# A change to a kernel

A Trainium2 kernel in raw Bass. Each change is traced through the code before it is run; then its result is given, and at the end why.

## The inputs

The reference program's inputs, by name, type and shape:

~~~text
L0_attn_x: float32 [16, 256, 256]
L0_attn_nu_log: float32 [32]
L0_attn_theta_log: float32 [32]
L0_attn_B_re: float32 [32, 256]
L0_attn_B_im: float32 [32, 256]
L0_attn_C_re: float32 [256, 32]
L0_attn_C_im: float32 [256, 32]
L0_attn_D: float32 [256]
L0_ffn_proj1: float32 [1024, 256]
L0_ffn_proj1_bias: float32 [1024]
L0_ffn_proj2: float32 [256, 1024]
L0_ffn_proj2_bias: float32 [256]
L0_ffn_gate_w: float32 [256, 8]
L1_attn_Wq: float32 [256, 3072]
L1_attn_Wkv_a: float32 [256, 128]
L1_attn_kv_norm_w: float32 [64]
L1_attn_Wkv_b: float32 [64, 4096]
L1_attn_Wo: float32 [2048, 256]
L1_ffn_base_w: float32 [256, 256]
L1_ffn_base_b: float32 [256]
L1_ffn_router_w: float32 [8, 256]
L1_ffn_router_b: float32 [8]
L1_ffn_lora_A: float32 [8, 256, 16]
L1_ffn_lora_B: float32 [8, 16, 256]
~~~

## The kernel

This version passes the check below. Parts that the changes do not touch are left out, as marked.

~~~python
import math
from contextlib import ExitStack
import numpy as np
import concourse.bass as bass
from concourse import mybir
F32 = mybir.dt.float32
F32R = mybir.dt.float32r
I32 = mybir.dt.int32
ALU = mybir.AluOpType
ACT = mybir.ActivationFunctionType
AX = mybir.AxisListType
NB = 16
T = 256
D = 256
NH = 16
NT = NB * T // 128
NC = NB // 2
LN_EPS = 1e-5
RMS_EPS = 1.1920928955078125e-07
SCALE = 1.0 / float(np.sqrt(192))
# ... lines 21 to 32 left out
EARLY = 224
# ... lines 34 to 38 left out
LAST_Q_AT = {2: (1, 2), 3: (3, 0), 6: (5, 7), 7: (6,), 9: (4,)}
Q0_AT = {}
LAST_LORA, LAST_SUM, LAST_SPREAD = 152, 153, 149
# ... lines 42 to 51 stand in the diff
    *[f"x{c}" for c in range(NC)], "x0b", "ident", "const", "nuth", *[f"wu{i}" for i in range(4)], "b1",
    "wd0", "wd1", "bt", "ct", "vec", "wqr",
    "wn0", "wn1", "wm", "wo0", "wo1", "tr", "out0", "out1", "c0", "c1",
    *[f"d{i}" for i in range(3)],
    "tx", "f1", "f2", "bu", "y", "wn_t", "wo_t", "ty", "mi_t", "tk", "tm", "q", "lo", "s", "pv", "o",
# ... lines 57 to 65 stand in the diff
        self.e = e
        self.sems = sems
        self.reached = {}
    def wait_ge(self, name, value):
        if value > self.reached.get(name, 0):
            self.e.wait_ge(self.sems[name], value)
            self.reached[name] = value
# ... lines 73 to 82 left out
def tiles(n):
    kind = unit(n)[1]
    if kind == "T":
        at = [(q, EARLY * e + 64 * q) for e in range(2) for q in range(3)]
    else:
        at = [(6, 0), (7, 256)] if kind == "W" else [(3, 0), (4, 128), (5, 320)]
# ... lines 89 to 134 left out
def build(nc, x, consts, rows, vecs, w1t, w2t, b1c, bt, ct, nuth, wqn, wkbt, wqr, wkva, wvbt, wo,
          baset, lorab, loraa, routert, out):
    ctx = ExitStack()
    with ctx:
        SEM = {name: ctx.enter_context(nc.semaphore(name)) for name in SEMAPHORES}
        def sb(name, shape, dt=F32, where=ctx):
            return where.enter_context(nc.sbuf_tensor(name, shape, dt))
        X = sb("X", [128, NT, D])
# ... lines 143 to 152 left out
        wq_hi = sb("wq_hi", [128, 2, NH // 2, 256], F32R)
# ... lines 154 to 159 left out
        st1 = sb("st1", [128, 4, 6])
        mv1 = sb("mv1", [128, 4, 2])
        rs1 = sb("rs1", [128, 6, 4])
        ri1 = sb("ri1", [128, 4], I32)
        l0 = ExitStack()
        stage = [sb(f"stage{i}", [128, 2048], F32, l0) for i in range(3)]
        stk = sb("stk", [128, 2, 512], F32, l0)
# ... lines 167 to 188 left out
        xn = [sb(f"xn{i}", [128, 4, D], F32, l0) for i in range(3)]
        z0 = sb("z0", [128, 4, D], F32, l0)
        th0 = sb("th0", [128, 4, D], F32, l0)
        par = sb("par", [128, 64], F32, l0)
        pari = sb("pari", [128, 4], I32, l0)
        trig = sb("trig", [128, 16, 16], F32, l0)
        st0 = sb("st0", [128, 4, 6], F32, l0)
        mv0 = sb("mv0", [128, 4, 2], F32, l0)
        rs0 = sb("rs0", [128, 5, 4], F32, l0)
        ri0 = sb("ri0", [128, 4], I32, l0)
# ... lines 199 to 203 left out
        yn = [sb(f"yn{i}", [128, 2, D], F32, l1) for i in range(2)]
        ML = sb("ML", [128, 2, 264], F32, l1)
# ... lines 206 to 209 left out
        kr = sb("kr", [128, 4, 2, 32], F32, l1)
# ... lines 211 to 233 left out
        z1 = spare[2]
# ... lines 235 to 238 left out
        tbank, fbank, obank, ubank, wbank = bank[0], (bank[1], bank[2]), (bank[4], bank[3], bank[6]), bank[5], bank[7]
# ... lines 240 to 252 left out
        def freed_by(kind, i):
# ... lines 254 to 260 left out
            return {"o": [("ob", i + 1)], "ty": [("yth", i + 1), ("ytl", i + 1)], "mi": [("mi", i + 1)],
                    "tk": [("kt", i + 1)], "tm": [("mt", i + 1), ("mtl", i + 1)], "lo": [("z1", i + 1)]}[kind]
        st3 = stage[0][:, :].rearrange("p (k n) -> p k n", k=2)
        st8 = stage[1][:, :].rearrange("p (k n) -> p k n", k=8)
        wrs = stage[2][:, :].rearrange("p (k q n) -> p k q n", k=2, q=NH // 2)
        wms = stage[2][:, 0:1040].rearrange("p (k n) -> p k n", k=2)
        lbs = stage[2][:, 1040:1296]
        bts = stk[:, 0, 0:256].rearrange("p (k n) -> p k n", k=2)
# ... lines 269 to 274 stand in the diff
            return par[:, i:i + n]
        def latent_pair(b, qt, pair):
            at = ring[jplace[("v", 4 * b + 2 * pair)] % RING]
            return PS[:, at:at + 2, :].rearrange("p i (u t) -> p i u t", u=2)[:, :, :, 128 * qt:128 * qt + 128]
        def evacuated(b, qt):
            return 4 * b + max(EVAC.index((qt, pair)) for pair in range(2)) + 1
        def normed_rows(b):
            return xn[2][:, 2 * b:2 * b + 2, :] if b < 2 else yn[b % 2][:, :, :]
        def by_head(t, pair):
            return t[:, 4 * pair:4 * pair + 4, :].rearrange("p (i u) t -> p i u t", i=2)
        def after_weights(w):
            w.wait_ge("wo_t", 4)
            w.wait_ge("wml", 1)
# ... lines 288 to 290 left out
        def after_up(w):
            w.wait_ge("f1", 8 * NC)
        def after_mlp(w):
            w.wait_ge("f1", 8 * NC)
            w.wait_ge("f2", 16 * NC)
            w.wait_ge("hsl", 8 * NC)
            w.wait_ge("hsh", 8 * NC)
            w.wait_ge("bu", NC)
        def after_l0(w):
            after_mlp(w)
            w.wait_ge("xo", 2 * NC)
            w.wait_ge("th0", 2 * NC)
            w.wait_ge("dx", 2 * NC)
# ... lines 304 to 316 left out
        def place(e, w, b, h, heads=range(4)):
# ... lines 318 to 320 left out
            for i in heads:
                for j in range(2):
                    at, to = 64 * (1 - i % 2) + 32 * j, 2 * (i // 2)
# ... lines 324 to 328 left out
        def _(e):
# ... lines 330 to 417 left out
        def _(e):
# ... lines 419 to 427 left out
            def l0_turn(c, k):
                w.wait_ge("xn" if c else "xn0", c + 1)
                w.wait_ge("ident", 16)
                if c:
                    w.wait_ge("xth", 2 * c + k)
                    w.wait_ge("xtl", 2 * c + k)
                for j in range(4):
                    if j == 2:
                        w.wait_ge("xn", c + 1)
                    i = e.transpose(turned_bank(c, k)[:, 128 * j:128 * j + 128],
                                    xn[c % 3][:, j, 128 * k:128 * k + 128], ident)
                i.then_inc(SEM["tx"], 1)
# ... lines 440 to 487 left out
            def l0_y(c, b):
                w.wait_ge("rr", 1)
                w.wait_ge("zz", 2 * c + b + 1)
                w.wait_ge("sy", 2 * c + b)
                for j in range(2):
                    i = e.matmul(ubank[:, 256 * j:256 * j + 256], Z[b][:, 128 * j:128 * j + 128], RR[:, :],
                                 start=True, stop=True)
                i.then_inc(SEM["y"], 1)
            def w_nope(g, k):
                w.wait_ge("kwk", g + 1)
                w.wait_ge("wnh", 2 * g + k)
# ... lines 499 to 506 stand in the diff
                w.wait_ge("wnh", 4)
                w.wait_ge("wnl", 4)
                w.wait_ge("woh", 2 * g + i2)
                w.wait_ge("wol", 2 * g + i2)
                wv = stage[g][:, :].rearrange("p (h d) -> p h d", h=8)
                for j in range(2):
                    for half in range(2):
                        h = 4 * half + 2 * i2 + j
# ... lines 515 to 517 left out
            def free_shared(kind, i):
# ... lines 519 to 524 left out
                elif place < 3:
                    w.wait_ge("gelu", 8 * NC)
                elif place < 5:
                    w.wait_ge("z0", 2 * NC - 2 if place == 3 else 2 * NC - 1)
                else:
                    w.wait_ge("kt", 1)
            def y_ready(b):
                w.wait_ge("yth", b + 1)
                w.wait_ge("ytl", b + 1)
            def l1_turn(b, bk):
                w.wait_ge("yn", b + 1)
# ... lines 536 to 561 left out
            def l1_lora(b):
# ... lines 563 to 575 left out
                for t in range(2):
                    i = three(bk[:, 256 * t:256 * t + 256], MT[:, t, :], MTL[:, t, :], LB[0][:, :], LB[1][:, :],
                              False, True, skip=True)
# ... lines 579 to 597 left out
            def l1_s(n):
                b, kind, half, p = unit(n)
# ... lines 600 to 609 left out
                if kind == "T":
                    at = 0
                    Q = QT[:, both_halves(b), p, :, :, :]
                    for kb in range(3):
# ... lines 614 to 618 left out
                        at = to
# ... lines 620 to 625 left out
            def l1_pv(b, blocks, units):
# ... lines 627 to 634 left out
                for kb in range(end):
                    q = max(first, kb)
                    at = slice(64 * (kb % 2), 64 * (kb % 2) + 64)
# ... lines 638 to 661 left out
            for g in range(L0_STEPS):
                if g == 56:
                    w.wait_ge("woh", 4)
                    w.wait_ge("wol", 4)
# ... lines 666 to 671 left out
                if g == 64:
                    w.wait_ge("mi", 2)
                    l1_tm(0, wbank)
                if g == 66:
                    w.wait_ge("mt", 1)
                    w.wait_ge("mtl", 1)
                    l1_tk(0, wbank)
                if g == 0:
                    l0_first()
                elif g < 8 * NC:
# ... lines 682 to 689 stand in the diff
                    w_nope(0, 1)
                if g == 28:
                    w_nope(1, 0)
# ... lines 693 to 699 left out
                    w_o(1, 0)
                if g == 53:
                    w_o(1, 1)
# ... lines 703 to 709 stand in the diff
                    l0_down((g - 2) // 8, (g - 2) % 8)
                if g == 65:
# ... lines 712 to 719 stand in the diff
            l1_q(0, 5)
            l1_q(0, 7)
            l1_q(0, 2)
# ... lines 723 to 765 left out
        def _(e):
# ... lines 767 to 771 left out
            def w2_high(n):
                sl = slice(2 * n, 2 * n + 2)
                w.wait_ge(f"wd{n // 2}", 16)
                e.activation(w2h[:, sl, :], st8[:, sl, :], ACT.Copy).then_inc(SEM["w2h"], 1)
            def x_high(c, k):
# ... lines 777 to 779 left out
                e.activation(xh[c % 2][:, k, :], turned_bank(c, k)[:, :], ACT.Copy).then_inc(SEM["xth"], 1)
            def l0_gelu(g):
# ... lines 782 to 789 left out
                e.activation(hh[g % 3][:, :], hs[g % 2][:, :], ACT.Copy).then_inc(SEM["hsh"], 1)
            def l0_tanh(c, b):
                sl = slice(2 * b, 2 * b + 2)
                w.wait_ge("z0", 2 * c + b + 1)
                w.wait_ge("x1a", 2 * c + b - 1)
                e.activation(th0[:, sl, :], z0[:, sl, :], ACT.Tanh, scale=0.5).then_inc(SEM["th0"], 1)
            def rotated_tables():
                w.wait_ge("cs", 1)
                w.wait_ge("mag", 1)
                e.activation(tci[:, :], tc, ACT.Copy, scale=col(6)).then_inc(SEM["tab"], 1)
                e.activation(tsi[:, :], tsn, ACT.Copy, scale=col(7)).then_inc(SEM["tab"], 1)
            def b_high():
                w.wait_ge("bt", 16)
                e.activation(bh[:, :, :], bts, ACT.Copy).then_inc(SEM["bh"], 1)
            def m_high():
# ... lines 805 to 815 stand in the diff
                             ACT.Copy, scale=-SCALE).then_inc(SEM["wnh"], 1)
            def o_high(g, i2):
                rows_ = slice(4 * g + 2 * i2, 4 * g + 2 * i2 + 2)
                w.wait_ge("wo_t", 2 * g + i2 + 1)
                w.wait_ge("wmh", 1)
                w.wait_ge("wml", 1)
                w.wait_ge("wm", 80)
                e.activation(woe_hi[:, rows_, :], wbank[:, :].rearrange("p (j d) -> p j d", j=2),
                             ACT.Copy).then_inc(SEM["woh"], 1)
            def y_high(b, bk):
# ... lines 826 to 833 left out
                e.activation(yh[b % 3][:, :, :], bk[:, :].rearrange("p (k n) -> p k n", k=2),
                             ACT.Copy).then_inc(SEM["yth"], 1)
            def misc(b, t, bk):
# ... lines 837 to 840 left out
                w.wait_ge("kvw", b)
                w.wait_ge("kvr", b)
                e.activation(ML[:, t, :], bk[:, 0:264], ACT.Copy).then_inc(SEM["mi"], 1)
# ... lines 844 to 855 left out
            def queries(b, u):
                g = u // 2
                src = jof("q", 8 * b + u)[:, :].rearrange("p (j n c) -> p j n c", j=2, n=8)
# ... lines 859 to 882 left out
            def exps(n):
                M, S = SM[n % 5], st_b[n % 4]
# ... lines 885 to 889 left out
            def latents(b, qt):
# ... lines 891 to 893 left out
                for pair in range(2):
# ... lines 895 to 898 left out
                    e.activation(by_head(oh[qt], pair), latent_pair(b, qt, pair), ACT.Copy).then_inc(SEM["oth"], 1)
            def normed(b):
                w.wait_ge("rs", b + 1 if b > 1 else 1)
# ... lines 902 to 910 left out
                j.then_inc(SEM["yn"], 1)
            def weighed(b):
                w.wait_ge("rs", b + 2)
# ... lines 914 to 920 left out
                for t in range(2):
                    j = e.activation(KV[b % 2][:, t, 0:64], ML[:, t, 0:64], ACT.Copy, scale=rs1[:, 4, t:t + 1])
                j.then_inc(SEM["kvw"], 1)
            e.dma_start(X[:, 0:2, :].rearrange("p a b -> p (a b)"), x[:, 0:2 * D]).then_inc(SEM["x0"], 16)
            w.wait_ge("par", 1)
            e.activation(trig[:, 15, 0:1], tsn[:, 0:1], ACT.Gelu)
            w1_high(0)
# ... lines 928 to 940 stand in the diff
                if g == 59:
                    misc(0, 1, wbank)
                if g == 61:
# ... lines 944 to 950 left out
                if g == 55:
                    y_high(0, wbank)
                if g in (1, 3, 5, 6):
                    w2_high((1, 3, 5, 6).index(g))
                if g == 38:
                    o_high(0, 0)
                if g == 46:
                    o_high(0, 1)
                if g == 51:
# ... lines 960 to 971 stand in the diff
                    normed(1)
                if g == 21:
# ... lines 974 to 1040 left out
        def _(e):
            w = Waits(e, SEM)
            count = {"bn": 0, "ln": 0, "mg": 0, "rot": 0, "bn1": 0, "kv": 0, "gt": 0}
            def took(name, k=1):
                count[name] += k
                w.wait_ge(name, count[name])
            def rsqrt(name, v, eps, t, ti):
                full, y, a, half = t[:, 0, :], t[:, 4, :], t[:, 1, :], t[:, 3, :]
                e.tensor_scalar(half, v, eps, -0.5, ALU.add, ALU.mult).then_inc(SEM[name], 1)
                e.tensor_scalar(full, v, eps, None, ALU.add).then_inc(SEM[name], 1)
                took(name, 2)
                e.tensor_scalar(ti, full.bitcast(I32), -0.5, 1597463007.0, ALU.mult, ALU.add).then_inc(SEM[name], 1)
                took(name)
                src = ti.bitcast(F32)
                yield
                for n in range(3):
                    dst = t[:, 2, :] if n == 0 else full if n == 1 else y
                    e.tensor_tensor(a, src, src, ALU.mult).then_inc(SEM[name], 1)
                    took(name)
                    e.tensor_tensor(a, a, half, ALU.mult).then_inc(SEM[name], 1)
                    took(name)
                    yield
                    e.scalar_tensor_tensor(dst, a, 1.5, src, ALU.add, ALU.mult).then_inc(SEM[name], 1)
                    took(name)
# ... lines 1065 to 1088 stand in the diff
                j.then_inc(SEM["xn"], 1)
            def l0_norm(c):
                l0_stats(c)
                w.wait_ge("bn", count["bn"])
                yield
                yield from rsqrt("ln", mv0[:, :, 1], LN_EPS, rs0, ri0[:, :])
                l0_normed(c)
            def magnitude():
# ... lines 1097 to 1099 left out
                w.wait_ge("nu", 1)
# ... lines 1101 to 1159 left out
                e.tensor_tensor(LB[1][:, :], lbs, LB[0][:, :].bitcast(F32), ALU.subtract).then_inc(SEM["lbl"], 1)
                e.tensor_tensor(wm_lo[:, :, :], wms, wm_hi[:, :, :].bitcast(F32),
                                ALU.subtract).then_inc(SEM["wml"], 1)
            def x_low(c, k):
                w.wait_ge("tx", 2 * c + k + 1)
                w.wait_ge("xth", 2 * c + k + 1)
                w.wait_ge("f1", 8 * (c - 1))
                w.wait_ge("bu", c - 1)
                e.tensor_tensor(xl[c % 2][:, k, :], turned_bank(c, k)[:, :], xh[c % 2][:, k, :].bitcast(F32),
                                ALU.subtract).then_inc(SEM["xtl"], 1)
            def h_low(g):
                w.wait_ge("gelu", g + 1)
                w.wait_ge("hsh", g + 1)
                w.wait_ge("f2", 2 * (g - 2))
                e.tensor_tensor(hl[g % 3][:, :], hs[g % 2][:, :], hh[g % 3][:, :].bitcast(F32),
                                ALU.subtract).then_inc(SEM["hsl"], 1)
            def scan(c):
                w.wait_ge("bu", c + 1)
                w.wait_ge("tab", 2)
                w.wait_ge("mag", 1)
                w.wait_ge("zz", 2 * c)
                w.wait_ge("rot", count["rot"])
                for b in range(2):
                    r, s = slice(64 * b, 64 * b + 64), slice(256 * b, 256 * b + 256)
                    e.tensor_tensor(g1[r, :], ubank[0:64, s], tci[r, :], ALU.mult).then_inc(SEM["rot"], 1)
                    e.tensor_tensor(g2[r, :], ubank[64:128, s], tsi[r, :], ALU.mult).then_inc(SEM["rot"], 1)
                took("rot", 4)
                e.tensor_tensor(g3[:, :], g1[:, :], g2[:, :], ALU.add).then_inc(SEM["rot"], 1)
                took("rot")
                e.tensor_tensor_scan(gs[:, :], par[:, 5:6].broadcast_to([128, T]), g3[:, :], 0.0, ALU.mult,
                                     ALU.add).then_inc(SEM["rot"], 1)
                took("rot")
                for b in range(2):
                    r = slice(64 * b, 64 * b + 64)
                    w.wait_ge("y", 2 * (c - 1) + b + 1)
                    e.tensor_tensor(Z[b][0:64, :], gs[r, :], tc[r, :], ALU.mult)
                    e.tensor_tensor(Z[b][64:128, :], gs[r, :], tsn[r, :], ALU.mult).then_inc(SEM["zz"], 1)
            def skip(c, b):
                s0 = xn[c % 3][:, 2 * b:2 * b + 2, :]
                w.wait_ge("xn", c + 1)
                w.wait_ge("vec", 32)
                w.wait_ge("tx", 2 * c + 2)
                e.tensor_tensor(s0, s0, VEC0[:, OFF_D:OFF_D + D].unsqueeze(1).broadcast_to([128, 2, D]),
                                ALU.mult).then_inc(SEM["dx"], 1)
            def states_out(c, b):
                s0 = xn[c % 3]
                w.wait_ge("y", 2 * c + b + 1)
                w.wait_ge("dx", 2 * c + b + 1)
                e.tensor_tensor(s0[:, 2 * b:2 * b + 2, :], ubank[:, :].rearrange("p (a d) -> p a d", a=2),
                                s0[:, 2 * b:2 * b + 2, :], ALU.add).then_inc(SEM["sy"], 1)
            def l0_sum(c):
                w.wait_ge("f2", 16 * c + 16)
                w.wait_ge("vec", 32)
                w.wait_ge("xo", 2 * c)
                bb = VEC0[:, OFF_B2:OFF_B2 + D].unsqueeze(1).broadcast_to([128, 2, D])
                for b in range(2):
                    e.tensor_tensor(z0[:, 2 * b:2 * b + 2, :],
                                    obank[(2 * c + b) % 3][:, :].rearrange("p (a d) -> p a d", a=2), bb,
                                    ALU.add).then_inc(SEM["z0"], 1)
            def l0_gate(c, b):
                sl = slice(2 * b, 2 * b + 2)
                w.wait_ge("th0", 2 * c + b + 1)
                e.scalar_tensor_tensor(z0[:, sl, :], th0[:, sl, :], 1.0, z0[:, sl, :], ALU.add,
                                       ALU.mult).then_inc(SEM["x1a"], 1)
            def l0_out(c, b):
                s0, sl = xn[c % 3], slice(2 * b, 2 * b + 2)
                xs = slice(4 * c + 2 * b, 4 * c + 2 * b + 2)
                w.wait_ge("x1a", 2 * c + b + 1)
                w.wait_ge("sy", 2 * c + b + 1)
                e.tensor_tensor(s0[:, sl, :], s0[:, sl, :], z0[:, sl, :], ALU.mult).then_inc(SEM["x1b"], 1)
                w.wait_ge("x1b", 2 * c + b + 1)
                e.scalar_tensor_tensor(X[:, xs, :], s0[:, sl, :], 0.5, X[:, xs, :], ALU.mult,
                                       ALU.add).then_inc(SEM["xo"], 1)
            def rope_low(k):
                w.wait_ge("wrh", k + 1)
                e.scalar_tensor_tensor(wq_lo[:, k, :, 128:256], wrs[:, k, :, :], -SCALE,
                                       wq_hi[:, k, :, 128:256].bitcast(F32), ALU.mult,
                                       ALU.subtract).then_inc(SEM["wrl"], 1)
# ... lines 1238 to 1261 left out
            def y_low(b, bk):
# ... lines 1263 to 1271 left out
                e.tensor_tensor(yl[b % 3][:, :, :], bk[:, :].rearrange("p (k n) -> p k n", k=2),
                                yh[b % 3][:, :, :].bitcast(F32), ALU.subtract).then_inc(SEM["ytl"], 1)
            def l1_kv(b):
                cl = ML[:, :, 0:64]
                w.wait_ge("mi", 2 * b + 2)
                e.tensor_tensor(sq[:, :, :], cl, cl, ALU.mult).then_inc(SEM["kv"], 1)
                took("kv")
                w.wait_ge("rs", b + 1 if b else 0)
                e.tensor_reduce(lv[:, 0, :], sq[:, :, :], AX.X, ALU.add).then_inc(SEM["kv"], 1)
                count["kv"] += 1
            def l1_gate(b):
# ... lines 1283 to 1286 left out
                w.wait_ge("fill", 1)
                e.tensor_tensor(LR[:, :, 0, :], ML[:, :, 256:264], rb, ALU.add).then_inc(SEM["gt"], 1)
# ... lines 1289 to 1291 left out
                j.then_inc(SEM["gt"], 1)
                took("gt")
                yield
                e.memset(top[:, :, 2:8], 3e38).then_inc(SEM["gt"], 1)
                took("gt")
                for t in range(2):
                    j = e.match_replace(LR[:, t, 2:4, :], top[:, t, :], LR[:, t, 0:2, :], -BIG)
# ... lines 1299 to 1304 stand in the diff
                for _ in range(GATE_REST):
                    yield
                G = ex[:, :, 0, :]
                w.wait_ge("gx", b + 1)
                e.tensor_tensor(G, G, ex[:, :, 1, :], ALU.subtract).then_inc(SEM["gt"], 1)
                took("gt")
                e.tensor_reduce(lv[:, 5, :], G, AX.X, ALU.add).then_inc(SEM["gt"], 1)
                took("gt")
                yield
# ... lines 1314 to 1326 stand in the diff
                w.wait_ge("lo", b)
                e.tensor_tensor(MTL[:, :, :], bk[:, 0:256].rearrange("p (t n) -> p t n", t=2),
                                MT[:, :, :].bitcast(F32), ALU.subtract).then_inc(SEM["mtl"], 1)
            def gate_sum(b):
                bb = VEC[:, 0:D].rearrange("p (j n) -> p j n", j=2).unsqueeze(1).broadcast_to([128, 2, 2, 128])
# ... lines 1332 to 1334 left out
                w.wait_ge("w1", b)
                e.tensor_tensor(z1[:, :, :].rearrange("p (t j) n -> p t j n", t=2),
                                jof("lo", b)[:, :].rearrange("p (t j n) -> p t j n", t=2, j=2), bb, ALU.add).then_inc(SEM["z1"], 1)
            def weigh(b):
                w.wait_ge("th1", b + 1)
                e.scalar_tensor_tensor(w1b[b % 2][:, :, :], w1b[b % 2][:, :, :], 1.0, z1[:, :, :], ALU.add,
                                       ALU.mult).then_inc(SEM["w1"], 1)
            def turn_queries(b, g):
                r = g_nth[4 * b + g] - 1
                src = jof("q", 8 * b + 2 * g + 1)[:, :].rearrange("p (j n c) -> p j n c", j=2, n=8)
# ... lines 1345 to 1362 left out
            def most(n):
# ... lines 1364 to 1369 left out
                if unit(n)[1] == "T":
                    at = 0
                    for kb in range(3):
# ... lines 1373 to 1375 left out
                        at = to
# ... lines 1377 to 1388 left out
            def turn_weights(n):
                b, kind, h, p = unit(n)
                M = SM[n % 5]
# ... lines 1392 to 1397 left out
                def turn(slot, q, at, k, some=2):
                    src = M[:, at:at + 32 * some * k].rearrange("p (q k c) -> p q k c", q=some, c=32)
# ... lines 1400 to 1414 left out
            def latents_low(b, qt):
                w.wait_ge("pv", b + 1 + (b == NB - 1 and qt))
                for pair in range(2):
                    w.wait_ge("o", 2 * (b - 1) + qt + 1)
                    w.wait_ge("oth", 4 * b + EVAC.index((qt, pair)) + 1)
                    e.tensor_tensor(by_head(ol[qt], pair), latent_pair(b, qt, pair),
                                    by_head(oh[qt], pair).bitcast(F32), ALU.subtract).then_inc(SEM["otl"], 1)
            def gated_out(k):
                w.wait_ge("o", k + 1)
                w.wait_ge("w1", k // 2 + 1)
# ... lines 1425 to 1428 left out
                half = slice(2 * (k % 2), 2 * (k % 2) + 2)
                e.scalar_tensor_tensor(fo[k % 2][:, :].rearrange("p (j n) -> p j n", j=2),
                                       jof("o", k)[:, 0:256].rearrange("p (j n) -> p j n", j=2), 0.5,
                                       w1b[k // 2 % 2][:, half, :], ALU.mult, ALU.mult).then_inc(SEM["ob"], 1)
            def go(thread, steps=1000):
                for _ in range(steps):
                    next(thread, None)
            e.memset(hs[0][:, 0:256], 0.0).then_inc(SEM["zero"], 1)
            go(l0_norm(0))
            w1_low(0)
# ... lines 1439 to 1448 stand in the diff
                if g == 48:
                    l1_norm(0)
                    l1_norm(1)
                if g in (1, 3, 5, 6):
# ... lines 1453 to 1480 stand in the diff
                c, r = divmod(g - 11, 8)
                if r == 0 and 0 <= c < NC:
                    l0_gate(c, 1)
                if g == 2:
                    norm = l0_norm(1)
                go(norm, {2: 1, 3: 4}.get(g, 9))
# ... lines 1487 to 1503 left out
                if g == 5:
                    make = magnitude()
# ... lines 1506 to 1508 left out
                if g == 54:
                    y_low(0, wbank)
# ... lines 1511 to 1513 left out
                    nope_low(0, 1)
                if g == 28:
# ... lines 1516 to 1527 stand in the diff
                    o_low(0, 1)
                if g == 51:
# ... lines 1530 to 1532 left out
            go(gate)
# ... lines 1534 to 1586 left out
        def _(e):
# ... lines 1588 to 1592 left out
                e.tensor_scalar(dst, src, a, b, o1, o2).then_inc(SEM["par"], 1)
# ... lines 1594 to 1597 left out
                e.tensor_tensor(dst, a, b, o).then_inc(SEM["par"], 1)
# ... lines 1599 to 1629 left out
            ODD, EVEN, SUMS, PAIRS = (trig[:, i:i + n, :] for i, n in ((0, 3), (3, 3), (6, 4), (10, 2)))
            q1, q2, q4 = (trig[:, i, :] for i in (12, 13, 14))
            for k in range(7):
                at = SUMS[:, 3, :] if k == 6 else (ODD if k % 2 else EVEN)[:, k // 2, :]
# ... lines 1634 to 1675 left out
            w.wait_ge("par", done[0])
            e.tensor_tensor(CS[:, :, 128:256], CS[:, :, 128:256], G[:, :, 0:128], ALU.add).then_inc(SEM["cs"], 1)
            w.wait_ge("const", 16)
            w.wait_ge("ct", 16)
            e.tensor_scalar(RR[:, :], RR[:, :], sgnc, 1.0, ALU.mult, ALU.mult).then_inc(SEM["rr"], 1)
            def rope_tables():
# ... lines 1682 to 1687 left out
                i.then_inc(SEM["rt"], 1)
            rooted = [0]
            def then(i):
                i.then_inc(SEM["lr"], 1)
# ... lines 1692 to 1704 stand in the diff
                    then(e.tensor_scalar(a, a, 1.5, None, ALU.add))
                    last = e.tensor_tensor(dst, src, a, ALU.mult)
                    if dst is y:
                        last.then_inc(SEM["rl"], 1)
                    else:
                        then(last)
                    src = dst
            krs = [0]
            def weigh_factors(what, g):
                w.wait_ge("vec", 32)
                w.wait_ge(f"w{'n' if what == 'kwk' else 'o'}{g}", 32)
# ... lines 1716 to 1718 left out
            def key_turn(b):
                r = ML[:, :, 64:128].rearrange("p t (j n) -> p t j n", j=2)
                w.wait_ge("mi", 2 * b + 2)
                w.wait_ge("rt", 1)
                w.wait_ge("kvr", b)
                if b == 0:
                    after_weights(w)
                e.tensor_tensor(kr[:, 0:2, :, :], r, rope_c[:, :, :, :], ALU.mult).then_inc(SEM["kr"], 1)
                e.tensor_tensor(kr[:, 2:4, :, :], r, rope_s[:, :, :, :], ALU.mult).then_inc(SEM["kr"], 1)
                krs[0] += 2
                w.wait_ge("kr", krs[0])
                if b == 1:
                    after_up(w)
                elif b:
                    w.wait_ge("tk", b - 1)
                for j in range(2):
# ... lines 1735 to 1740 stand in the diff
                e.tensor_tensor(A[:, 0, 0, :, :], A[:, 0, 0, :, :], A[:, 1, 1, :, :], ALU.subtract)
                e.tensor_tensor(A[:, 0, 1, :, :], A[:, 0, 1, :, :], A[:, 1, 0, :, :], ALU.add).then_inc(SEM["qq"], 1)
            def normalise(n):
                P, S = SM[n % 5], st_b[n % 4]
                w.wait_ge("r", n + 1)
                for j, (_, at) in enumerate(tiles(n)):
                    i = e.tensor_scalar(P[:, at], P[:, at], S[:, 2, j:j + 1], 1.0, ALU.mult, ALU.mult)
                i.then_inc(SEM["n"], 1)
            def clean():
                after_mlp(w)
                for i in range(5):
                    e.memset(SM[i][:, :], 0.0).then_inc(SEM["clean"], 1)
            steps = [0]
            def ended(i):
                i.then_inc(SEM["nw"], 1)
                steps[0] += 1
                w.wait_ge("nw", steps[0])
            def factors(j):
                full, half, a, y = rs1[:, 0, :], rs1[:, 1, :], rs1[:, 2, :], rs1[:, 4, :]
                latents = (lv[:, 0, :], 1.0 / 64, RMS_EPS)
                if j == 0:
                    parts = ((0, mv1[:, :, 1], 1.0, LN_EPS, 4),)
                    w.wait_ge("bn1", 4)
                else:
                    parts = ((0, *latents, 2), (2, mv1[:, 0:2, 1], 1.0, LN_EPS, 2))[:2 if 1 < j <= NB - 2 + 1 else 1]
                    w.wait_ge("kv", 2 * j)
                    w.wait_ge("bn1", 2 * min(j + 1, NB) if j > 1 else 0)
                w.wait_ge("yn", min(j, NB) if j > 1 else 2 * j)
                w.wait_ge("kvw", j - 1)
# ... lines 1770 to 1775 left out
                src = ri1[:, :].bitcast(F32)
                for n in range(3):
# ... lines 1778 to 1786 left out
                    src = dst
                    yield
                at, k = parts[-1][0], parts[-1][4]
# ... lines 1790 to 1793 left out
            def go(thread, k):
                for _ in range(k):
                    next(thread, None)
            def residual(k):
                w.wait_ge("ob", k + 1)
                e.tensor_tensor(fo[k % 2][:, :], fo[k % 2][:, :], X[:, k, :], ALU.add).then_inc(SEM["oc"], 1)
            chain = iter(())
            for g in range(L0_STEPS):
# ... lines 1802 to 1812 left out
                if g == 48:
                    after_weights(w)
                    e.memset(LR[:, :, 1, :], 3e38).then_inc(SEM["fill"], 1)
                if g == 18:
                    weigh_factors("kwk", 0)
                if g == 23:
                    weigh_factors("kwk", 1)
                if g == 37:
                    weigh_factors("kwv", 0)
                if g == 47:
                    weigh_factors("kwv", 1)
                if g == 54:
# ... lines 1825 to 1830 stand in the diff
            for n in range(STEPS):
                b, m = n // UNITS, n % UNITS
                if m == KV_AT and b + 1 < NB:
# ... lines 1834 to 1839 stand in the diff
                c, i = divmod(n - 1, UNITS)
                if 0 <= c < NB - 1:
                    for u in queries_at(c + 1, i):
# ... lines 1843 to 1925 left out
~~~

## The check

Each version is built for the chip and then run in the instruction-level simulator with its race detector on. The run must end, and the outputs must be finite and agree with the reference within bounds. A version can fail by a data race, a semaphore race, a deadlock, NaN or inf, wrong values, a read of memory that it has not written, or a refusal by the build. The simulator fills memory that was never written with NaN and refuses most reads of bytes that still belong to an earlier tile. The race detector takes semaphore waits and drains, with what follows from them, as order. Queue order serves between TensorE's matmuls and transposes, except in the row-tile case below; on another engine it does not order a compute instruction's write after an earlier compute instruction's read, whatever the distance. It also counts as data races, when nothing orders them, two engines on one PSUM bank and 32-partition quadrant, reads included; two matmuls from different row tiles of one tiling mode into one bank and quadrant; and two Pool instructions in which different Q7 cores both read or both write the same 16 partitions, the cores being counted from each operand's start partition. A wait on an engine's compute instruction covers its earlier compute instructions. Most reads of SBUF or PSUM bytes last written under another tensor's name are refused, padding included.

## Change 1, to the kernel above

~~~diff
--- before.py
+++ after.py
@@ -42,10 +42,12 @@
 KV_AT, GATE_AT, SCALE_AT, NORM_AT, YN_AT = 1, 2, 6, 0, 4
 TURN_AT, TM_AT, TK_AT, LORA_AT, MISC_AT = 6, 6, 8, 8, (8, 9)
 GATE_REST = 9
+PRODUCT_AT = 5
 TURN_FIRST = (5, 13, 20, 28, 36, 44, 52)
 BU_AT = (7, 14, 20, 28, 36, 44, 52, 60)
 SCAN_AT = (10, 14, 20, 28, 36, 44, 52, 60)
-Y_AT = ((12, 16, 22, 30, 38, 46, 54, 62), (13, 17, 23, 31, 39, 47, 55, 63))
+Y_AHEAD = {8 * c + 6: c for c in range(2, NC)}
+Y_BEHIND = {12: (0, 0), 13: (0, 1), 16: (1, 0), 17: (1, 1), **{8 * c + 7: (c, 1) for c in range(2, NC)}}
 L0_STEPS = 70
 RING = 6
 SEMAPHORES = (
@@ -57,9 +59,9 @@
     "w1h", "w2h", "bh", "xth", "gelu", "hsh", "th0", "wrh", "wnh", "wmh", "lbh", "woh",
     "yth", "tab", "mi", "kt", "qn", "gx", "mt", "th1", "p", "oth",
     "zero", "w1l", "w2l", "bl", "xtl", "hsl", "bn", "ln", "xn0", "xn", "mg", "mag", "rot", "dx", "zz", "sy", "z0", "x1a", "x1b", "xo",
-    "wrl", "wnl", "wml", "lbl", "mtl", "wol", "bn1", "yn", "ytl", "kv", "kvw", "gt", "gsub", "gated", "z1", "w1",
+    "wrl", "wnl", "wml", "lbl", "mtl", "wol", "bn1", "yn", "ytl", "kv", "kvw", "gt", "gsub", "gf", "z1", "w1",
     "st", "mx", "r", "qa", "pt", "otl", "ob",
-    "clean", "par", "cs", "nu", "rr", "rt", "fill", "rl", "lr", "kr", "kvr", "n", "qq", "nw", "rs", "oc", "kwk", "kwv",
+    "gated", "clean", "par", "cs", "nu", "rr", "rt", "fill", "rl", "lr", "kr", "kvr", "n", "qq", "nw", "rs", "oc", "kwk", "kwv",
 )
 class Waits:
     def __init__(self, e, sems):
@@ -269,6 +271,8 @@
         LR = lg[:, 0:64].rearrange("p (t k x) -> p t k x", t=2, k=4)
         ex = lg[:, 64:96].rearrange("p (t k x) -> p t k x", t=2, k=2)
         top = lg[:, 96:112].rearrange("p (t x) -> p t x", t=2)
+        def norm_buffers(c):
+            return (st1, mv1, rs1, ri1) if c == 3 else (st0, mv0, rs0, ri0)
         def turned_bank(c, k):
             return wbank if c == 0 and k else tbank
         def col(i, n=1):
@@ -499,8 +503,10 @@
                 w.wait_ge("wnl", 2 * g + k)
                 wn = stage[g][:, :].rearrange("p (h d) -> p h d", h=8)
                 for j in range(8):
-                    i = e.matmul(wbank[:, 64 * j:64 * j + 64], wn[:, j, 128 * k:128 * k + 128],
-                                 stk[:, g, 64 * j:64 * j + 64], start=True, stop=True)
+                    for half in range(2):
+                        at = 128 * k + 64 * half
+                        i = e.matmul(wbank[64 * half:64 * half + 64, 64 * j:64 * j + 64], wn[:, j, at:at + 64],
+                                     stk[:, g, 64 * j:64 * j + 64], start=True, stop=True)
                 i.then_inc(SEM["wn_t"], 1)
             def w_o(g, i2):
                 w.wait_ge("kwv", g + 1)
@@ -682,8 +688,8 @@
                     l0_up(g // 8, g % 8)
                 if g in BU_AT:
                     l0_bu(BU_AT.index(g))
-                if g in Y_AT[0]:
-                    l0_y(Y_AT[0].index(g), 0)
+                if g in Y_AHEAD:
+                    l0_y(Y_AHEAD[g], 0)
                 if g == 21:
                     w_nope(0, 0)
                 if g == 25:
@@ -703,7 +709,7 @@
                 c, r = divmod(g - 6, 8)
                 if r == 0 and 0 <= c < NC - 1:
                     l0_turn(c + 1, 1)
-                if g in TURN_FIRST:
+                if g in TURN_FIRST and g != 13:
                     c = TURN_FIRST.index(g)
                     l0_turn(c + 1, 0)
                 if 0 <= g - 2 < 8 * NC:
@@ -712,8 +718,10 @@
                     l1_q(0, 1)
                 if g == 66:
                     l1_q(0, 3)
-                if g in Y_AT[1]:
-                    l0_y(Y_AT[1].index(g), 1)
+                if g == 13:
+                    l0_turn(2, 0)
+                if g in Y_BEHIND:
+                    l0_y(*Y_BEHIND[g])
             free_shared("ty", 1)
             l1_turn(1, jof("ty", 1))
             l1_q(0, 0)
@@ -805,11 +813,10 @@
                 w.wait_ge("wm", 80)
                 e.activation(LB[0][:, :], lbs, ACT.Copy).then_inc(SEM["lbh"], 1)
                 e.activation(wm_hi[:, :, :], wms, ACT.Copy).then_inc(SEM["wmh"], 1)
-            def rope_high():
+            def rope_high(k):
                 w.wait_ge("wqr", 16)
-                for k in range(2):
-                    e.activation(wq_hi[:, k, :, 128:256], wrs[:, k, :, :], ACT.Copy,
-                                 scale=-SCALE).then_inc(SEM["wrh"], 1)
+                e.activation(wq_hi[:, k, :, 128:256], wrs[:, k, :, :], ACT.Copy,
+                             scale=-SCALE).then_inc(SEM["wrh"], 1)
             def nope_high(g, k):
                 w.wait_ge("wn_t", 2 * g + k + 1)
                 e.activation(wq_hi[:, k, 4 * g:4 * g + 4, 0:128], wbank[:, :].rearrange("p (q n) -> p q n", q=4),
@@ -928,13 +935,9 @@
             x_high(0, 0)
             x_high(0, 1)
             for g in range(L0_STEPS):
-                if g == 10:
-                    rotated_tables()
                 c, r = divmod(g - 10, 8)
-                if r == 0 and 0 <= c < NC:
+                if r == 0 and 2 <= c < NC:
                     l0_tanh(c, 0)
-                c, r = divmod(g - 10, 8)
-                if r == 0 and 0 <= c < NC:
                     l0_tanh(c, 1)
                 if g == 57:
                     misc(0, 0, wbank)
@@ -960,12 +963,17 @@
                     o_high(1, 0)
                 if g == 53:
                     o_high(1, 1)
-                if g == 11:
-                    rope_high()
                 if g == 64:
                     weighed(0)
                 if g < 8 * NC:
                     l0_gelu(g)
+                if g == 10:
+                    rotated_tables()
+                if g in (10, 18):
+                    for half in range(2):
+                        l0_tanh((g - 10) // 8, half)
+                if g in (11, 12):
+                    rope_high(g - 11)
                 if g == 54:
                     normed(0)
                 if g == 56:
@@ -1065,24 +1073,27 @@
                     src = dst
                     yield
             def l0_stats(c):
+                stats, means, _, _ = norm_buffers(c)
                 w.wait_ge(f"x{c}", 16)
-                w.wait_ge("xn", c)
+                if c != 3:
+                    w.wait_ge("xn", c)
                 for i in range(4):
                     if c == 0 and i == 2:
                         w.wait_ge("x0b", 16)
-                    j = e.bn_stats(st0[:, i, :], X[:, 4 * c + i, :])
+                    j = e.bn_stats(stats[:, i, :], X[:, 4 * c + i, :])
                 j.then_inc(SEM["bn"], 1)
                 took("bn")
                 for i in range(4):
-                    j = e.bn_aggr(mv0[:, i, :], st0[:, i, :])
+                    j = e.bn_aggr(means[:, i, :], stats[:, i, :])
                 j.then_inc(SEM["bn"], 1)
                 count["bn"] += 1
             def l0_normed(c):
+                _, means, roots, _ = norm_buffers(c)
                 if c > 1:
                     w.wait_ge("rl", c - 1)
                 w.wait_ge("xo", 2 * (c - 2))
                 for i in range(4):
-                    j = e.tensor_scalar(xn[c % 3][:, i, :], X[:, 4 * c + i, :], mv0[:, i, 0:1], rs0[:, 4, i:i + 1],
+                    j = e.tensor_scalar(xn[c % 3][:, i, :], X[:, 4 * c + i, :], means[:, i, 0:1], roots[:, 4, i:i + 1],
                                         ALU.subtract, ALU.mult)
                     if c == 0 and i == 1:
                         j.then_inc(SEM["xn0"], 1)
@@ -1299,6 +1310,7 @@
                 j.then_inc(SEM["gt"], 1)
                 took("gt")
                 yield
+                w.wait_ge("gated", b)
                 for t in range(2):
                     j = e.tensor_scalar(ex[:, t, :, :], LR[:, t, 0:4:2, :], top[:, t, 0:1], None, ALU.subtract)
                 j.then_inc(SEM["gsub"], 1)
@@ -1314,13 +1326,7 @@
                 e.reciprocal(lv[:, 6, :], lv[:, 5, :]).then_inc(SEM["gt"], 1)
                 took("gt")
                 e.scalar_tensor_tensor(G, G, 2.0, lv[:, 6, :].unsqueeze(2).broadcast_to([128, 2, 8]), ALU.mult,
-                                       ALU.mult).then_inc(SEM["gt"], 1)
-                took("gt")
-                yield
-                for t in range(2):
-                    a = ML[:, t, 128:256].rearrange("p (x r) -> p x r", x=8)
-                    j = e.tensor_tensor(a, a, ex[:, t, 0, :].unsqueeze(2).broadcast_to([128, 8, 16]), ALU.mult)
-                j.then_inc(SEM["gated"], 1)
+                                       ALU.mult).then_inc(SEM["gf"], 1)
             def mids_low(b, bk):
                 w.wait_ge("tm", b + 1)
                 w.wait_ge("mt", b + 1)
@@ -1439,10 +1445,45 @@
             x_low(0, 0)
             x_low(0, 1)
             gate = norm = make = iter(())
+            def first_steps(g):
+                if g == 10:
+                    l0_stats(3)
+                if g in (12, 13, 16, 18):
+                    states_out(*{12: (0, 0), 13: (0, 1), 16: (1, 0), 18: (1, 1)}[g])
+                if g == 14:
+                    l0_gate(0, 1)
+                if g == 17:
+                    l0_sum(1)
+                h_low(g)
+                if g == 10:
+                    go(make)
+                    scan(0)
+                if g == 11:
+                    l0_normed(2)
+                if g == 12:
+                    skip(0, 1)
+                if g == 13:
+                    l0_gate(0, 0)
+                    x_low(2, 0)
+                if g == 14:
+                    x_low(2, 1)
+                    scan(1)
+                if g == 15:
+                    skip(1, 0)
+                if g == 16:
+                    l0_out(0, 0)
+                    l0_out(0, 1)
+                if g == 17:
+                    skip(1, 1)
             for g in range(L0_STEPS):
+                if 10 <= g < 19:
+                    first_steps(g)
+                    continue
                 c, r = divmod(g - 3, 8)
                 if r == 0 and 1 <= c < NC - 1:
                     l0_normed(c + 1)
+                if g == 19:
+                    l0_gate(1, 0)
                 c, r = divmod(g - 0, 8)
                 if r == 0 and 1 <= c < NC - 1:
                     l0_stats(c + 1)
@@ -1453,28 +1494,27 @@
                     w2_low((1, 3, 5, 6).index(g))
                 if g == 58:
                     l1_kv(0)
-                if g in (7, 13, 21, 29, 37, 45, 53, 61):
-                    c = (7, 13, 21, 29, 37, 45, 53, 61).index(g)
-                    skip(c, 0)
-                if g in (11, 16, 23, 31, 39, 47, 55, 63):
-                    c = (11, 16, 23, 31, 39, 47, 55, 63).index(g)
+                c, r = divmod(g - 5, 8)
+                if g == 7 or r == 0 and 2 <= c:
+                    skip(0 if g == 7 else c, 0)
+                c, r = divmod(g - 7, 8)
+                if r == 0 and 2 <= c:
                     skip(c, 1)
                 if g in (0, 2, 5):
                     w1_low((0, 2, 5).index(g) + 1)
                 if g in SCAN_AT:
-                    go(make)
                     scan(SCAN_AT.index(g))
                 if g == 65:
                     mids_low(0, wbank)
-                if g in Y_AT[0]:
-                    states_out(Y_AT[0].index(g), 0)
-                if g in Y_AT[1]:
-                    states_out(Y_AT[1].index(g), 1)
+                if g in Y_AHEAD:
+                    states_out(Y_AHEAD[g], 0)
+                if g in Y_BEHIND:
+                    states_out(*Y_BEHIND[g])
                 c, r = divmod(g - 9, 8)
                 if r == 0 and 0 <= c < NC:
                     l0_sum(c)
-                if g in (15, 18):
-                    rope_low((15, 18).index(g))
+                if g in (20, 22):
+                    rope_low((20, 22).index(g))
                 c, r = divmod(g - 10, 8)
                 if r == 0 and 0 <= c < NC:
                     l0_gate(c, 0)
@@ -1516,12 +1556,10 @@
                     nope_low(1, 0)
                 if g == 30:
                     nope_low(1, 1)
-                if g in (15, 24, 29, 37, 45, 53, 61, 69):
-                    c = (15, 24, 29, 37, 45, 53, 61, 69).index(g)
-                    l0_out(c, 0)
-                if g in (15, 24, 29, 37, 45, 53, 61, 69):
-                    c = (15, 24, 29, 37, 45, 53, 61, 69).index(g)
-                    l0_out(c, 1)
+                if g in (24, 29, 37, 45, 53, 61, 69):
+                    l0_out((24, 29, 37, 45, 53, 61, 69).index(g) + 1, 0)
+                if g in (24, 29, 37, 45, 53, 61, 69):
+                    l0_out((24, 29, 37, 45, 53, 61, 69).index(g) + 1, 1)
                 if g == 38:
                     o_low(0, 0)
                 if g == 46:
@@ -1692,13 +1730,15 @@
                 rooted[0] += 1
                 w.wait_ge("lr", rooted[0])
             def l0_roots(c):
-                full, a, y0, half, y = (rs0[:, i, :] for i in range(5))
+                _, means, roots, guess = norm_buffers(c)
+                full, a, y0, half, y = (roots[:, i, :] for i in range(5))
                 w.wait_ge("bn", 2 * c + 2)
-                w.wait_ge("xn", c)
-                then(e.tensor_scalar(full, mv0[:, :, 1], LN_EPS, None, ALU.add))
+                if c != 3:
+                    w.wait_ge("xn", c)
+                then(e.tensor_scalar(full, means[:, :, 1], LN_EPS, None, ALU.add))
                 then(e.tensor_scalar(half, full, -0.5, None, ALU.mult))
-                then(e.tensor_scalar(ri0[:, :], full.bitcast(I32), -0.5, 1597463007.0, ALU.mult, ALU.add))
-                src = ri0[:, :].bitcast(F32)
+                then(e.tensor_scalar(guess[:, :], full.bitcast(I32), -0.5, 1597463007.0, ALU.mult, ALU.add))
+                src = guess[:, :].bitcast(F32)
                 for dst in (y0, full, y):
                     then(e.tensor_tensor(a, src, src, ALU.mult))
                     then(e.tensor_tensor(a, a, half, ALU.mult))
@@ -1735,6 +1775,11 @@
                     i = e.tensor_tensor(KV[b % 2][:, :, 64 + 32 * j:96 + 32 * j], kr[:, 0:2, j, :],
                                         kr[:, 2:4, 1 - j, :], ALU.add)
                 i.then_inc(SEM["kvr"], 1)
+            def gate_product(b):
+                a = ML[:, :, 128:256].rearrange("p t (x r) -> p t x r", x=8)
+                w.wait_ge("gf", b + 1)
+                e.tensor_tensor(a, a, ex[:, :, 0, :].unsqueeze(3).broadcast_to([128, 2, 8, 16]),
+                                ALU.mult).then_inc(SEM["gated"], 1)
             def queries_sum(b, g):
                 A = turned_to(b, g // 2)[:, :, :, :, g % 2, :]
                 w.wait_ge("qa", g_nth[4 * b + g])
@@ -1825,6 +1870,8 @@
                     go(factors(0), 6)
                 if g == 59:
                     key_turn(0)
+                if g == 62:
+                    gate_product(0)
             clean()
             queries_sum(0, 2)
             queries_sum(0, 3)
@@ -1834,6 +1881,8 @@
                     key_turn(b + 1)
                     chain = factors(b + 2)
                 go(chain, 3)
+                if m == PRODUCT_AT and b + 1 < NB:
+                    gate_product(b + 1)
                 for u in Q0_AT.get(n - 1, ()):
                     if u % 2 == 1:
                         queries_sum(0, u // 2)
~~~

### Trace

1. Hunks in order.
 - Constants: `PRODUCT_AT`; `Y_AT` split into `Y_AHEAD` and `Y_BEHIND`.
 - Semaphores: `gated` moves to the Pool group, `gf` is new.
 - `norm_buffers(c)`: c = 3 uses st1, mv1, rs1, ri1 instead of st0, mv0, rs0, ri0.
 - `w_nope`: each M=128 matmul into wbank becomes two of M=64.
 - PE loop: the `l0_y` slots, and `l0_turn(2, 0)` at g=13, move after `l0_down`.
 - ACT: `rope_high(k)` split over g=11, 12; `rotated_tables` and early tanh move behind `l0_gelu`.
 - DVE: `l0_stats`/`l0_normed` take the buffers; `gate` waits `gated`, its product goes; `first_steps` replaces g=10..18; `skip`, `states_out`, `rope_low`, `l0_out` are re-indexed.
 - Pool: `l0_roots` takes the buffers; `gate_product` at g=62 and at m=5.

2. Y schedule. `Y_AHEAD` gives 22→2, 30→3, ..., 62→7. `Y_BEHIND` gives 12→(0,0), 13→(0,1), 16→(1,0), 17→(1,1), 23→(2,1), ..., 63→(7,1). All 16 pairs occur once, in the order that `w.wait_ge("sy", 2 * c + b)` needs. On DVE, `first_steps` runs `states_out` at 12, 13, 16, 18, then 22, 23 and on. Could `l0_bu(1)` at PE g=14 overwrite ubank too early? `l0_y(0,1)` is issued at the end of g=13 and drained by `states_out(0,1)` at DVE g=13; the waits inside `l0_bu` are in left-out lines, and the order is the same as before.

3. `w_nope`. The outputs are `wbank[64 * half:64 * half + 64, 64 * j:64 * j + 64]`, with stationary `wn[:, j, at:at + 64]` and K=128. Start partitions 0 and 64 are legal column tiles. Both halves use all rows, so no different row tiles share a bank and quadrant. Every matmul has `start=True, stop=True` and nothing accumulates, so clearing bits over the bank, as the Trainium skill's PSUM page describes, harms no earlier column. The increment on the last matmul covers the rest. Closed.

4. Buffers of c = 3. Shapes st1 [128,4,6], mv1 [128,4,2], rs1 [128,6,4] and ri1 [128,4] fit indices 0..4 of rs1. `l0_stats(3)` at g=10 drops the `xn` wait; its targets differ from those of c=2, whose mv0 is still to be read at g=11. The `bn` counts reach 6 after c=2 and 8 after c=3, all from DVE, and `l0_roots(3)` waits for 8. Does a later write of mv1 or rs1 race with `l0_normed(3)` at g=19? `l0_stats(4)` at g=24 makes DVE wait `xn` ≥ 4 before `l1_norm(0)` at g=48, and `l0_roots(4)` makes Pool wait the same before `factors(0)`. `rl` ≥ 2 before `l0_normed(3)` covers Pool's reads of mv1. Closed.

5. ACT and DVE at g=10. ACT issues `l0_gelu(10)`, then `rotated_tables` waits `mag` 1. DVE runs `h_low(10)`, which needs only `gelu` 11 and `hsh` 11, then `go(make)` and `scan(0)`, which waits `tab` 2. The gelu now precedes the table wait, so no cycle forms. Tanh for c=0 needs `z0` 2, from `l0_sum(0)` at g=9 in the ordinary loop. Closed.

6. Gates and outputs. `l0_gate(0,0)` at g=13 precedes `l0_gate(0,1)` at g=14, so `x1a` counts in order. `l0_out(0,·)` at g=16 gives `xo` 2; `l0_sum(1)` at g=17 waits `xo` 2. ACT tanh(1,·) at g=18 waits `z0` 3, 4. `l0_gate(1,0)` at g=19 precedes `l0_gate(1,1)`, selected by `divmod(g - 11, 8)`. The `l0_out` list (24, ..., 69) with `+ 1` gives c=1..7. Complete.

7. `rope_high`: g=11 gives k=0 and g=12 gives k=1. `rope_low` at 20, 22 waits `wrh` 1, 2. Both are issued earlier on ACT. Closed.

8. `gate_product(b)` runs on Pool over SBUF only: ML and ex. `w.wait_ge("gf", b + 1)` orders it after the last factor write; DVE waits `gated` b before rewriting ex. The broadcast shape [128,2,8,16] matches `a`. Each core keeps its own partitions. Closed on the printed lines.

9. `skip`, second halves: `c, r = divmod(g - 7, 8)` with `r == 0 and 2 <= c` selects g = 23, 31, ..., 63, so c=2..7. The next would be 71, outside the loop. `first_steps` issues skip(0,1) at 12, skip(1,0) at 15 and skip(1,1) at 17. Complete.

10. `skip`, first halves: `c, r = divmod(g - 5, 8)` and `if g == 7 or r == 0 and 2 <= c:`. g=7 gives skip(0,0); 21 gives c=2; 29 gives 3; 61 gives 7. What happens at the last trip? `L0_STEPS = 70`, so g reaches 69, and the same body acts there, for instance `l0_out(7, ·)`. divmod(64, 8) is (8, 0), so the condition holds and `skip(8, 0)` is issued. The removed tuple ended at 61, and the new test has no upper bound on c; NC = 16 // 2 = 8, so chunk 8 does not exist.

11. Following skip(8,0). Python raises no index error: `xn[c % 3]` is xn[2], with rows 0:2. Its first wait is `w.wait_ge("xn", c + 1)`, value 9. `Waits.wait_ge` emits it, since `reached` is at most 8. Increments of `xn`: one per `l0_normed`, on `j.then_inc(SEM["xn"], 1)`. The calls are `l0_norm(0)`, `l0_norm(1)`, `l0_normed(2)` in `first_steps` at g=11, and `l0_normed(c + 1)` under `1 <= c < NC - 1` at g = 19, 27, 35, 43, 51, 59, that is c=3..8?

12. Correction of the last count: `divmod(g - 3, 8)` at 19 gives c=2, so `l0_normed(3)`; 51 gives c=6, so `l0_normed(7)`; 59 gives c=7, which `c < NC - 1` = 7 rejects. The normalised chunks are 0..7, eight increments. `xn` therefore stops at 8 and the wait for 9 can never pass. The second new wait, `w.wait_ge("tx", 2 * c + 2)` = 18, is equally out of reach of 16 layer-0 turns.

13. Consequence: DVE stops inside g=69, before both `l0_out(7, ·)` calls later in that body. `xo` stays at 14 while `after_l0` asks for 2 * NC = 16, and no later DVE work starts. The other engines run dry waiting on DVE. No other engine supplies `xn`.

14. Weighing. The hunks of steps 2 to 9 close on the printed lines, and no earlier race showed itself. Step 12 is certain on every schedule: a wait for 9 on a semaphore that receives 8. The bound lost when the tuple became a divmod decides it, and the forecast is a deadlock, DVE waiting for `xn` 9 at g=69.

Verdict before the run: it deadlocks (chance of passing: 3 in 100).

### Result

The version deadlocked.

~~~text
DeadlockException: Deadlock detected!
simulate(): machine quiescent with 44 timeline(s) still parked — deadlock:
  core 0 I-10814: parked on SemWait { wait: SyncWait { sync_type: semaphore, id: 183, ant_name: Some("xn"), wait_mode: sem_ge_imm, wait_value: Some(9), wait_reg: None }, receive_overhead_ns: 11 }
  core 0 I-108: parked on SemWait { wait: SyncWait { sync_type: semaphore, id: 230, ant_name: Some("qq"), wait_mode: sem_ge_imm, wait_value: Some(4), wait_reg: None }, receive_overhead_ns: 0 }
  core 0 I-14135: parked on SemWait { wait: SyncWait { sync_type: semaphore, id: 213, ant_name: Some("qa"), wait_mode: sem_ge_imm, wait_value: Some(3), wait_reg: None }, receive_overhead_ns: 35 }
  core 0 I-2610: parked on SemWait { wait: SyncWait { sync_type: semaphore, id: 202, ant_name: Some("ytl"), wait_mode: sem_ge_imm, wait_value: Some(2), wait_reg: None }, receive_overhead_ns: 29 }
[cut]
~~~

## Trying a fix

Steps 10 to 12 name it: the parked `xn` wait for 9 is the first wait of `skip(8, 0)` at g=69, while only 8 increments exist. The new test must stop at `NC`. Its twin for second halves next fires at 71, outside the loop. The message is cut.

~~~diff
--- before.py
+++ after.py
@@ -1496,5 +1496,5 @@
                     l1_kv(0)
                 c, r = divmod(g - 5, 8)
-                if g == 7 or r == 0 and 2 <= c:
+                if g == 7 or r == 0 and 2 <= c < NC:
                     skip(0 if g == 7 else c, 0)
                 c, r = divmod(g - 7, 8)
~~~

With the bound, g = 7, 21, 29, ..., 61 remain, so `skip` runs 16 times and `dx` ends at the 16 that `after_l0` awaits. DVE then reaches both `l0_out(7, ·)` calls and brings `xo` to 16. The later units of `gate_product`, with `gf` and `gated`, have not run in full yet; a race or cycle there could have been hidden, since some of their partners are left out. A pass is likely. Chance of passing: 88 in 100.

The patched version passed the check.

The pass confirms that the bound lets DVE finish g=69 and that the later `gf` and `gated` waits meet no deadlock or race in the simulator; the patched version was not run on a chip. The patch cures the fault: the stray call is gone and nothing of the change is given up. The second-half test stays open above and needs a bound only if `L0_STEPS` grows. No hunk was tested alone.

## Why change 1 failed

A wait for a count is met only if the increments that the program issues add up to it; here each chunk gives one, and `NC = NB // 2` chunks exist. The removed tuple, which ended at 61, had kept the index in range. The rule comes from the code's counts and the message. On a chip (not run) the engine would wait likewise; the Trainium skill's page on debugging hangs lists unsatisfiable semaphore waits as a cause of kernel hangs.

The trace in hindsight. Steps 10 to 12 decided it. Step 11's "that is c=3..8?" was wrong, and step 12 corrected it. Step 5's "needs only" is wrong: `h_low(10)` also waits for `f2` 16, from PE; the forecast does not rest on it. Step 2 rested partly on left-out lines of `l0_bu`, and step 8 on unseen readers of the product; the patched version, which keeps those hunks, passes, which settles both for the check. Step 1 says too much of the `l0_y` slots: only `l0_y(0, 0)` and `l0_y(1, 0)` move behind `l0_down`; the `Y_AHEAD` calls stay ahead of it, and the calls with b=1 already followed it.

To carry over. When a tuple of loop steps is replaced by a divmod test, run the test at the last trips of the loop and compare the largest index with the count of chunks that the semaphores serve.
